# A change to a kernel

A Trainium2 kernel in Tile for eight cores. Each change is traced through the code before it is run; then its result is given, and at the end why.

## The inputs

From the reference program:

~~~python
kernel_name = 'mk_seq_postln_d1_jaxref_r8_549e9b'
_drawn_inputs = setup_float32
def setup_float32(seed: int=0):
    np.random.seed(seed)
    _w = jnp.asarray
    def _L0_attn_setup():
        import jax, jax.numpy as jnp
        import numpy as np
        HEAD_NUM = 16
        NEG_BIG = 1000000.0
        key = jax.random.key(0)
        ks = jax.random.split(key, 5)
        E = 128
        B, S = (1, 512)
        x = jax.random.normal(ks[0], (B, S, E), dtype=jnp.float32)
        W1 = jax.random.normal(ks[1], (E, 3 * E), dtype=jnp.float32) * (1.0 / np.sqrt(E))
        b1 = jax.random.normal(ks[2], (3 * E,), dtype=jnp.float32) * 0.02
        Wp = jax.random.normal(ks[3], (E, E), dtype=jnp.float32) * (1.0 / np.sqrt(E))
        bp = jax.random.normal(ks[4], (E,), dtype=jnp.float32) * 0.02
        return {'x': x, 'W1': W1, 'b1': b1, 'Wp': Wp, 'bp': bp}
    _L0_attn_in = _L0_attn_setup()
    def _L0_ffn_setup():
        import jax, jax.numpy as jnp
        import numpy as np
        DIM = 128
        def _reference_tuple_inner(x, W_r, W_k, W_v, mu_r, mu_k):
            B, T, C = x.shape
            x_prev = jnp.concatenate([jnp.zeros((B, 1, C), x.dtype), x[:, :-1, :]], axis=1)
            xr = mu_r * x + (1.0 - mu_r) * x_prev
            xk = mu_k * x + (1.0 - mu_k) * x_prev
            r = jax.nn.sigmoid(jnp.einsum('btc,dc->btd', xr, W_r))
            k = jnp.einsum('btc,dc->btd', xk, W_k)
            k_act = jnp.square(jax.nn.relu(k))
            out = r * jnp.einsum('btc,dc->btd', k_act, W_v)
            new_state = x[:, -1, :]
            return (out, new_state)
        key = jax.random.key(0)
        ks = jax.random.split(key, 6)
        B, T, C = (8, 256, DIM)
        x = jax.random.normal(ks[0], (B, T, C), dtype=jnp.float32)
        s = 1.0 / np.sqrt(C)
        W_r = jax.random.uniform(ks[1], (C, C), jnp.float32, -s, s)
        W_k = jax.random.uniform(ks[2], (C, C), jnp.float32, -s, s)
        W_v = jax.random.uniform(ks[3], (C, C), jnp.float32, -s, s)
        mu_r = jax.random.uniform(ks[4], (C,), jnp.float32)
        mu_k = jax.random.uniform(ks[5], (C,), jnp.float32)
        return {'x': x, 'W_r': W_r, 'W_k': W_k, 'W_v': W_v, 'mu_r': mu_r, 'mu_k': mu_k}
    _L0_ffn_in = _L0_ffn_setup()
    _d = {'L0_attn_x': _L0_attn_in['x'], 'L0_attn_W1': _L0_attn_in['W1'], 'L0_attn_b1': _L0_attn_in['b1'], 'L0_attn_Wp': _L0_attn_in['Wp'], 'L0_attn_bp': _L0_attn_in['bp'], 'L0_ffn_W_r': _L0_ffn_in['W_r'], 'L0_ffn_W_k': _L0_ffn_in['W_k'], 'L0_ffn_W_v': _L0_ffn_in['W_v'], 'L0_ffn_mu_r': _L0_ffn_in['mu_r'], 'L0_ffn_mu_k': _L0_ffn_in['mu_k']}
    _x0 = _d['L0_attn_x']
    _d['L0_attn_x'] = jax.random.normal(jax.random.fold_in(jax.random.key(0), 1), (16, 512, 128), dtype=_x0.dtype)
    del _x0
    return _d
def setup_float32(seed=0):
    import zlib
    import numpy as np
    out = dict(_drawn_inputs(seed))
    spreads = {}
    factors = {'L0_attn_b1': 3.065, 'L0_attn_bp': 2.784, 'L0_ffn_W_r': 3.182, 'L0_ffn_mu_r': 6.298}
    for name, (base, spread) in spreads.items():
        noise = np.random.default_rng([zlib.crc32(name.encode()), seed]).standard_normal(out[name].shape)
        drawn = base * np.exp(spread * noise) if base else spread * noise
        out[name] = jnp.asarray(drawn.astype(out[name].dtype))
    for name, factor in factors.items():
        out[name] = (out[name] * factor).astype(out[name].dtype)
    return out
def setup_inputs():
    return {k: jnp.asarray(v).astype(jnp.bfloat16) for k, v in setup_float32(0).items()}
~~~

## The kernel

This version passes the check below.

~~~python
import concourse.bass as bass
from concourse import mybir
BF = mybir.dt.bfloat16
F32 = mybir.dt.float32
ALU = mybir.AluOpType
ACT = mybir.ActivationFunctionType
PSUM = bass.MemoryType.PSUM
def input_shard_spec():
    return {"L0_attn_x": (("core_a", "core_b", "hbm"), None, None)}
def kernel(tc, ins, outs):
    nc = tc.nc
    x, W1, b1 = ins["L0_attn_x"], ins["L0_attn_W1"], ins["L0_attn_b1"]
    Wp, bp = ins["L0_attn_Wp"], ins["L0_attn_bp"]
    W_r, W_k, W_v = ins["L0_ffn_W_r"], ins["L0_ffn_W_k"], ins["L0_ffn_W_v"]
    mu_r, mu_k = ins["L0_ffn_mu_r"], ins["L0_ffn_mu_k"]
    out = outs[0]
    out_v = out[:, :, :].rearrange("(r b) (t p) f -> b t p r f", b=2, p=128)
    B, T, NB, H = 2, 512, 4, 16
    E = mybir.EngineType
    ENG = {E.PE, E.Activation, E.DVE, E.Pool}
    SCALE = float(8.0 ** -0.5)
    EPS = 1e-5
    with (
        tc.tile_pool(name="const", bufs=1) as cp,
        tc.tile_pool(name="work", bufs=3) as wp,
        tc.tile_pool(name="probs", bufs=6) as prp,
        tc.tile_pool(name="ps_s", bufs=2, space=PSUM) as ps_s,
        tc.tile_pool(name="ps_pv", bufs=2, space=PSUM) as ps_pv,
        tc.tile_pool(name="ps_t", bufs=2, space=PSUM) as ps_t,
    ):
        x_tok = cp.tile([128, B, NB, 128], BF, name="x_tok")
        xv = x[:, :, :].rearrange("b (t p) e -> b p t e", p=128)
        w1 = cp.tile([128, H, 3, 8], BF, name="w1")
        nc.sync.dma_start(out=x_tok[:, 0, 0], in_=xv[0][:, 0])
        nc.scalar.dma_start(out=w1[:].rearrange("p h s d -> p (h s d)"), in_=W1[:, :])
        b1_row = cp.tile([1, 3, H, 8], BF, name="b1_row")
        for s in range(3):
            nc.scalar.dma_start(out=b1_row[:, s], in_=b1[None, :].rearrange("o (h s d) -> o s h d", s=3, d=8)[:, s])
        nc.sync.dma_start(out=x_tok[:, 0, 1:4], in_=xv[0][:, 1:4])
        nc.sync.dma_start(out=x_tok[:, 1], in_=xv[1])
        wp_sb = cp.tile([128, 128], BF, name="wp_sb")
        nc.sync.dma_start(out=wp_sb[:], in_=Wp[:, :])
        bp_row = cp.tile([1, 128], BF, name="bp_row")
        nc.sync.dma_start(out=bp_row[:], in_=bp[None, :])
        wf_raw = cp.tile([128, 3, 128], BF, name="wf_raw")
        for k, w in enumerate((W_r, W_k, W_v)):
            nc.sync.dma_start(out=wf_raw[:, k], in_=w[:, :])
        mu_col = cp.tile([128, 2], BF, name="mu_col")
        nc.sync.dma_start(out=mu_col[:, 0:1], in_=mu_r[:, None])
        nc.sync.dma_start(out=mu_col[:, 1:2], in_=mu_k[:, None])
        ones_row = cp.tile([1, 128], BF, name="ones_row")
        nc.vector.memset(ones_row[:], 1.0)
        warm = cp.tile([1, 1], F32, name="warm")
        nc.scalar.activation(warm[:], ones_row[:, 0:1], ACT.Exp)
        ident = cp.tile([128, 128], BF, name="ident")
        nc.gpsimd.memset(ident[:], 1.0)
        nc.gpsimd.affine_select(ident[:], ident[:], pattern=[[-1, 128]], compare_op=ALU.is_equal,
                                fill=0.0, base=0, channel_multiplier=1)
        hm = cp.tile([128, 4], F32, name="hm")
        hb = cp.tile([128, 16], BF, name="hb")
        nc.gpsimd.memset(hb[:], 1.0)
        nc.gpsimd.affine_select(hb[:], hb[:], pattern=[[-8, 16]], compare_op=ALU.is_ge,
                                fill=0.0, base=0, channel_multiplier=1)
        nc.gpsimd.affine_select(hb[:], hb[:], pattern=[[8, 16]], compare_op=ALU.is_ge,
                                fill=0.0, base=7, channel_multiplier=-1)
        nc.vector.tensor_reduce(out=hm[:], in_=hb[:].rearrange("p (g i) -> p i g", i=4),
                                axis=mybir.AxisListType.X, op=ALU.add)
        nhalf = cp.tile([128, 2], F32, name="nhalf")
        nc.vector.memset(nhalf[:], -0.5)
        mk = cp.tile([128, 192], BF, name="mk")
        nc.gpsimd.memset(mk[:], 1.0)
        nc.gpsimd.affine_select(mk[0:64, 0:64], mk[0:64, 0:64], pattern=[[1, 64]], compare_op=ALU.is_ge,
                                fill=0.0, base=0, channel_multiplier=-1)
        nc.gpsimd.affine_select(mk[64:128, 0:64], mk[64:128, 0:64], pattern=[[1, 64]], compare_op=ALU.is_ge,
                                fill=0.0, base=0, channel_multiplier=-1)
        nc.gpsimd.affine_select(mk[64:128, 64:128], mk[64:128, 64:128], pattern=[[1, 64]], compare_op=ALU.is_ge,
                                fill=0.0, base=0, channel_multiplier=-1)
        nc.gpsimd.affine_select(mk[0:64, 128:192], mk[0:64, 128:192], pattern=[[1, 64]], compare_op=ALU.is_ge,
                                fill=0.0, base=0, channel_multiplier=-1)
        xT = cp.tile([128, B, T], BF, name="xT")
        qd = cp.tile([128, B, T], BF, name="qd")
        kT = cp.tile([128, B, T], BF, name="kT")
        qz = cp.tile([128, B, NB, 4, 128], BF, name="qz")
        vt = cp.tile([128, B, NB, H, 9], BF, name="vt")
        vr = cp.tile([128, B, NB, 8, 9], BF, name="vr")
        vc = cp.tile([128, B, NB, 8, 18], BF, name="vc")
        bias_c = cp.tile([128, 3], F32, name="bias_c")
        x1T = cp.tile([128, B, T + 2], BF, name="x1T")
        nc.gpsimd.memset(vt[:, :, :, :, 8:9], 1.0)
        nc.gpsimd.memset(vr[:, :, :, :, 8:9], 1.0)
        nc.gpsimd.memset(vc[:], 0.0)
        nc.gpsimd.memset(vc[0:64, :, :, :, 8:9], 1.0)
        nc.gpsimd.memset(vc[64:128, :, :, :, 17:18], 1.0)
        nc.gpsimd.memset(x1T[:, :, 0:2], 0.0)
        wq = cp.tile([128, 128], BF, name="wq")
        wk = cp.tile([128, 128], BF, name="wk")
        def prep(b, t0, t1, q_on_act):
            n, lo = t1 - t0, t0 * 128
            w = n * 128
            hi = lo + w
            ps_x = ps_t.tile([128, 1024], BF, name="ps_x", tag="t")
            for t in range(n):
                nc.tensor.transpose(ps_x[:, t * 128:(t + 1) * 128], x_tok[:, b, t0 + t], ident[:])
            nc.vector.tensor_copy(xT[:, b, lo:hi], ps_x[:, 0:w])
            yield
            ps_q = ps_t.tile([128, 512], F32, name="ps_q", tag="t")
            nc.tensor.matmul(ps_q[:, 0:w], wq[:], xT[:, b, lo:hi], start=True, stop=True)
            if q_on_act:
                nc.scalar.activation(qd[:, b, lo:hi], ps_q[:, 0:w], ACT.Identity, bias=bias_c[:, 0:1])
            else:
                nc.vector.tensor_scalar(qd[:, b, lo:hi], ps_q[:, 0:w], bias_c[:, 0:1], None, op0=ALU.add)
            ps_k = ps_t.tile([128, 512], F32, name="ps_k", tag="t")
            nc.tensor.matmul(ps_k[:, 0:w], wk[:], xT[:, b, lo:hi], start=True, stop=True)
            nc.vector.tensor_scalar(kT[:, b, lo:hi], ps_k[:, 0:w], bias_c[:, 1:2], None, op0=ALU.add)
            yield
            for i in range(4):
                nc.vector.tensor_scalar(qz[:, b, t0:t1, i, :], qd[:, b, lo:hi].rearrange("p (t q) -> p t q", q=128),
                                        hm[:, i:i + 1], None, op0=ALU.mult)
            yield
            ps_v = ps_t.tile([128, 4, H, 8], F32, name="ps_v", tag="t")
            ps_r = ps_t.tile([128, 4, 8, 8], F32, name="ps_r", tag="t")
            wv = w1[:, :, 2, :]
            wvo = w1[:].rearrange("p (j two) s d -> p j two s d", two=2)[:, :, 1, 2, :]
            for t in range(n):
                o = lo + t * 128
                nc.tensor.matmul(ps_v[:, t], xT[:, b, o:o + 128], wv, start=True, stop=True)
                nc.tensor.matmul(ps_r[0:64, t], xT[:, b, o + 64:o + 128], wvo, start=True, stop=True)
                nc.tensor.matmul(ps_r[64:128, t], xT[:, b, o:o + 64], wvo, start=True, stop=True)
            nc.vector.tensor_copy(vt[:, b, t0:t1, :, 0:8], ps_v[:, 0:n])
            nc.vector.tensor_copy(vr[:, b, t0:t1, :, 0:8], ps_r[:, 0:n])
            ev = vt[:, b, t0:t1].rearrange("p t (j two) d -> p t j two d", two=2)[:, :, :, 0, 0:8]
            for t in range(n):
                nc.gpsimd.tensor_copy(vc[0:64, b, t0 + t, :, 0:8], ev[0:64, t])
                nc.gpsimd.tensor_copy(vc[64:128, b, t0 + t, :, 9:17], vr[64:128, b, t0 + t, :, 0:8])
            yield
        bp2 = cp.tile([1, 128], BF, name="bp2")
        mu_f = cp.tile([128, 2, 2], F32, name="mu_f")
        wmix = cp.tile([128, 2, 2, 128], BF, name="wmix")
        wv_t = cp.tile([128, 128], BF, name="wv_t")
        def weights():
            bv_c = cp.tile([128, 1], BF, name="bv_c")
            nc.vector.tensor_copy(bv_c[:], bias_c[:, 2:3])
            ps_bp = ps_t.tile([128, 512], F32, name="ps_bp", tag="t")
            nc.tensor.matmul(ps_bp[0:1, 0:128], bv_c[:], wp_sb[:], start=True, stop=False)
            nc.tensor.matmul(ps_bp[0:1, 0:128], ones_row[:, 0:1], bp_row[:], start=False, stop=True)
            nc.vector.tensor_copy(bp2[:], ps_bp[0:1, 0:128])
            nc.vector.tensor_copy(mu_f[:, :, 0], mu_col[:])
            nc.vector.tensor_scalar(mu_f[:, :, 1], mu_col[:], -1.0, 1.0, op0=ALU.mult, op1=ALU.add)
            yield
            ps_w = ps_t.tile([128, 1024], BF, name="ps_w", tag="t")
            for k in range(3):
                nc.tensor.transpose(ps_w[:, k * 128:(k + 1) * 128], wf_raw[:, k], ident[:])
            for k in range(2):
                for c in range(2):
                    nc.vector.tensor_scalar(wmix[:, k, c], ps_w[:, k * 128:(k + 1) * 128], mu_f[:, k, c:c + 1], None,
                                            op0=ALU.mult)
            nc.vector.tensor_scalar(wv_t[:], ps_w[:, 256:384], 0.5, None, op0=ALU.mult)
            yield
        every = [[cp.tile([128, 8, 128], BF, name=f"ev{b}{t}") for t in range(NB)] for b in range(B)]
        def scores(slot):
            b, qb, kb, gp = slot
            s = ps_s.tile([128, 2, 512], F32, name="s", tag="s")
            k0 = kb * 128
            if kb < qb:
                for gg in range(2):
                    r = slice(32 * (2 * gp + gg), 32 * (2 * gp + gg) + 32)
                    nc.tensor.matmul(s[:, gg], kT[r, b, k0:k0 + 128], qz[r, b, qb], start=True, stop=True)
                return s
            for gg in range(2):
                r = slice(32 * (2 * gp + gg), 32 * (2 * gp + gg) + 32)
                qi = qz[r, b, qb].rearrange("p (pr two) q -> p two pr q", two=2)
                sv = s[:, gg, 0:384].rearrange("p (pr c) -> p pr c", c=192)
                kf, kl = kT[r, b, k0:k0 + 64], kT[r, b, k0 + 64:k0 + 128]
                nc.tensor.matmul(sv[0:64, :, 0:128], kf, qi[:, 0], start=True, stop=True)
                nc.tensor.matmul(sv[64:128, :, 64:128], kl, qi[:, 0, :, 64:128], start=True, stop=True)
                nc.tensor.matmul(sv[0:64, :, 128:192], kl, qi[:, 1, :, 64:128], start=True, stop=True)
                nc.tensor.matmul(sv[64:128, :, 0:64], kf, qi[:, 1, :, 0:64], start=True, stop=True)
                nc.tensor.matmul(sv[64:128, :, 128:192], kf, qi[:, 1, :, 64:128], start=True, stop=True)
            return s
        def expo(slot, s):
            b, qb, kb, gp = slot
            p = prp.tile([128, 2, 512], BF, name="p", tag="p")
            if kb < qb:
                nc.scalar.activation(p[:], s[:], ACT.Exp, scale=SCALE)
            else:
                nc.scalar.activation(p[:, :, 0:384], s[:, :, 0:384], ACT.Exp, scale=SCALE)
                pv4 = p[:, :, 0:384].rearrange("p g (pr c) -> p g pr c", c=192)
                nc.vector.tensor_tensor(pv4, pv4, mk[:].unsqueeze(1).unsqueeze(1).broadcast_to([128, 2, 2, 192]),
                                        ALU.mult)
            return p
        pvs = {}
        def pvmm(slot, p):
            b, qb, kb, gp = slot
            first = kb == qb and gp == 0
            last = gp == 1 and kb == (qb - 1 if qb else 0)
            if first:
                pvs[b, qb] = ps_pv.tile([128, 512], F32, name="pv", tag="pv")
            pv = pvs[b, qb]
            if kb < qb:
                for gg in range(2):
                    for i in range(4):
                        h = 4 * (2 * gp + gg) + i
                        nc.tensor.matmul(pv[:, h * 9:(h + 1) * 9], p[:, gg, i * 128:(i + 1) * 128], vt[:, b, kb, h],
                                         start=False, stop=last, skip_group_check=True)
            else:
                for gg in range(2):
                    for pr in range(2):
                        j = 2 * (2 * gp + gg) + pr
                        c = gg, pr * 192
                        st = first and gg == 0 and pr == 0
                        o = j * 18
                        nc.tensor.matmul(pv[0:64, o:o + 18], p[:, gg, c[1]:c[1] + 64], vc[:, b, kb, j],
                                         start=st, stop=last, skip_group_check=True)
                        nc.tensor.matmul(pv[64:128, o:o + 9], p[:, gg, c[1] + 64:c[1] + 128], vt[:, b, kb, 2 * j],
                                         start=st, stop=last, skip_group_check=True)
                        nc.tensor.matmul(pv[64:128, o + 9:o + 18], p[:, gg, c[1] + 128:c[1] + 192], vr[:, b, kb, j],
                                         start=False, stop=last, skip_group_check=True)
            return last
        def ln_stats(src, tag):
            st = wp.tile([128, 6], F32, name="st", tag="st" + tag)
            nc.vector.bn_stats(st[:], src)
            mv = wp.tile([128, 2], F32, name="mv", tag="mv" + tag)
            nc.vector.bn_aggr(mv[:], st[:])
            ve = wp.tile([128, 1], F32, name="ve", tag="ve" + tag)
            nc.vector.tensor_scalar(ve[:], mv[:, 1:2], EPS, None, op0=ALU.add)
            rs = wp.tile([128, 1], F32, name="rs", tag="rs" + tag)
            nc.gpsimd.tensor_tensor(rs[:], ve[:], nhalf[:, 0:1], ALU.pow)
            return mv, rs
        def tail(cc, b, qb):
            pv3 = pvs[b, qb][:, 0:144].rearrange("p (h d) -> p h d", d=9)
            rec = wp.tile([128, H], F32, name="rec", tag="rec")
            nc.vector.reciprocal(rec[:], pv3[:, :, 8])
            a = wp.tile([128, H, 8], BF, name="a", tag="a")
            nc.vector.tensor_tensor(a[:], pv3[:, :, 0:8], rec[:].unsqueeze(2).broadcast_to([128, H, 8]), ALU.mult)
            yield
            ps_a = ps_t.tile([128, 1024], BF, name="ps_a", tag="t")
            nc.tensor.transpose(ps_a[:, 0:128], a[:].rearrange("p h d -> p (h d)"), ident[:])
            aT = wp.tile([128, 128], BF, name="aT", tag="aT")
            nc.vector.tensor_copy(aT[:], ps_a[:, 0:128])
            yield
            ps1 = ps_t.tile([128, 512], F32, name="ps1", tag="t")
            nc.tensor.matmul(ps1[:, 0:128], xT[:, b, qb * 128:(qb + 1) * 128], ident[:], start=True, stop=False)
            nc.tensor.matmul(ps1[:, 0:128], ones_row[:], bp2[:], start=False, stop=False)
            nc.tensor.matmul(ps1[:, 0:128], aT[:], wp_sb[:], start=False, stop=True)
            mv, rs = ln_stats(ps1[:, 0:128], "1")
            yield
            x1 = wp.tile([128, 128], BF, name="x1", tag="x1")
            nc.vector.tensor_scalar(x1[:], ps1[:, 0:128], mv[:, 0:1], rs[:], op0=ALU.subtract, op1=ALU.mult)
            yield
            ps_x1 = ps_t.tile([128, 1024], BF, name="ps_x1", tag="t")
            nc.tensor.transpose(ps_x1[:, 0:128], x1[:], ident[:])
            o = 2 + qb * 128
            nc.vector.tensor_copy(x1T[:, b, o:o + 128], ps_x1[:, 0:128])
            yield
            cur, prev = x1T[:, b, o:o + 128], x1T[:, b, o - 1:o + 127]
            ps2 = ps_t.tile([128, 512], F32, name="ps2", tag="t")
            nc.tensor.matmul(ps2[:, 0:128], wmix[:, 1, 0], cur, start=True, stop=False)
            nc.tensor.matmul(ps2[:, 0:128], wmix[:, 1, 1], prev, start=False, stop=True)
            nc.tensor.matmul(ps2[:, 128:256], cur, wmix[:, 0, 0], start=True, stop=False)
            nc.tensor.matmul(ps2[:, 128:256], prev, wmix[:, 0, 1], start=False, stop=True)
            kr = wp.tile([128, 128], BF, name="kr", tag="kr")
            nc.vector.tensor_scalar(kr[:], ps2[:, 0:128], 0.0, None, op0=ALU.max)
            th = wp.tile([128, 128], BF, name="th", tag="th")
            nc.scalar.activation(th[:], ps2[:, 128:256], ACT.Tanh, scale=0.5)
            ka = wp.tile([128, 128], BF, name="ka", tag="ka")
            nc.vector.tensor_tensor(ka[:], kr[:], kr[:], ALU.mult)
            yield
            ps3 = ps_t.tile([128, 512], F32, name="ps3", tag="t")
            nc.tensor.matmul(ps3[:, 0:128], ka[:], wv_t[:], start=True, stop=True)
            u = wp.tile([128, 128], F32, name="u", tag="u")
            nc.vector.scalar_tensor_tensor(u[:], th[:], 1.0, ps3[:, 0:128], op0=ALU.add, op1=ALU.mult)
            s2 = wp.tile([128, 128], F32, name="s2", tag="s2")
            nc.vector.tensor_tensor(s2[:], u[:], x1[:], ALU.add)
            mv, rs = ln_stats(s2[:], "2")
            yield
            y = wp.tile([128, 128], BF, name="y", tag="y", bufs=8)
            nc.vector.tensor_scalar(y[:], s2[:], mv[:, 0:1], rs[:], op0=ALU.subtract, op1=ALU.mult)
            ev = every[b][qb]
            k = qb * 2 + b
            cc.remote_dma_broadcast_einops(ev[:], y[:], remote_sem=cc.sems[k], repeat="R p f -> S p R f")
            cc.wait_inc(cc.sems[k], 16, acquire=[ev[:]])
            nc.sync.dma_start(out=out_v[b][qb], in_=ev[:])
            yield
        def drain(gen):
            for _ in gen:
                pass
        ps_b = ps_t.tile([128, 512], F32, name="ps_b", tag="t")
        for s in range(3):
            nc.tensor.matmul(ps_b[:, s:s + 1], b1_row[:, s].rearrange("p h d -> p (h d)"), ones_row[:, 0:1], start=True, stop=True)
        nc.vector.tensor_copy(bias_c[:], ps_b[:, 0:3])
        nc.vector.tensor_copy(wq[:].rearrange("p (h d) -> p h d", d=8), w1[:, :, 0, :])
        nc.scalar.copy(wk[:].rearrange("p (h d) -> p h d", d=8), w1[:, :, 1, :])
        drain(prep(0, 0, 1, True))
        order = [(0, 0), (0, 1), (1, 0), (1, 1), (0, 2), (1, 2), (0, 3), (1, 3)]
        slots = [(b, qb, kb, gp) for b, qb in order for kb in [qb] + list(range(qb)) for gp in range(2)]
        before = {1: [(prep(0, 1, 4, False), 99)], 3: [(prep(1, 0, 4, False), 99)], 4: [(weights(), 1)]}
        with tc.collective(replica_groups=[list(range(8))], sems=8,
                           shared_outs=[e[:] for row in every for e in row]) as cc:
            with tc.manual_schedule(engines=ENG):
                S, P = {0: scores(slots[0])}, {}
                running = []
                lag = 2
                n = len(slots)
                for i in range(n + lag):
                    for gen, steps in before.get(i, []):
                        drain(gen)
                    if i + 1 < n:
                        S[i + 1] = scores(slots[i + 1])
                    if i < n:
                        P[i] = expo(slots[i], S.pop(i))
                    if i >= lag:
                        j = i - lag
                        if pvmm(slots[j], P.pop(j)):
                            running.append(tail(cc, *slots[j][0:2]))
                    for gen in list(running):
                        if next(gen, 0) == 0:
                            running.remove(gen)
                while running:
                    for gen in list(running):
                        if next(gen, 0) == 0:
                            running.remove(gen)
~~~

## The check

Each version is built for the chip and then run in the instruction-level simulator with its race detector on. The run must end, and the outputs must be finite and agree with the reference within bounds. A version can fail by a data race, a semaphore race, a deadlock, NaN or inf, wrong values, a read of memory that it has not written, or a refusal by the build. The simulator fills memory that was never written with NaN and refuses most reads of bytes that still belong to an earlier tile. Tile gives a tile its slot at its first write; tiles of one tag take their slots in the order in which the code first writes them, while other ready work may be reordered; a deadlock over slots is found when the kernel is built.

## Change 1, to the kernel above

~~~diff
--- before.py
+++ after.py
@@ -28,16 +28,16 @@
         tc.tile_pool(name="ps_pv", bufs=2, space=PSUM) as ps_pv,
         tc.tile_pool(name="ps_t", bufs=2, space=PSUM) as ps_t,
     ):
-        x_tok = cp.tile([128, B, NB, 128], BF, name="x_tok")
-        xv = x[:, :, :].rearrange("b (t p) e -> b p t e", p=128)
+        x_tok = cp.tile([128, NB, B, 128], BF, name="x_tok")
+        xv = x[:, :, :].rearrange("b (t p) e -> t p b e", p=128)
         w1 = cp.tile([128, H, 3, 8], BF, name="w1")
-        nc.sync.dma_start(out=x_tok[:, 0, 0], in_=xv[0][:, 0])
+        nc.sync.dma_start(out=x_tok[:, 0], in_=xv[0])
         nc.scalar.dma_start(out=w1[:].rearrange("p h s d -> p (h s d)"), in_=W1[:, :])
         b1_row = cp.tile([1, 3, H, 8], BF, name="b1_row")
         for s in range(3):
             nc.scalar.dma_start(out=b1_row[:, s], in_=b1[None, :].rearrange("o (h s d) -> o s h d", s=3, d=8)[:, s])
-        nc.sync.dma_start(out=x_tok[:, 0, 1:4], in_=xv[0][:, 1:4])
-        nc.sync.dma_start(out=x_tok[:, 1], in_=xv[1])
+        for t in range(1, NB):
+            nc.sync.dma_start(out=x_tok[:, t], in_=xv[t])
         wp_sb = cp.tile([128, 128], BF, name="wp_sb")
         nc.sync.dma_start(out=wp_sb[:], in_=Wp[:, :])
         bp_row = cp.tile([1, 128], BF, name="bp_row")
@@ -67,71 +67,42 @@
                                 axis=mybir.AxisListType.X, op=ALU.add)
         nhalf = cp.tile([128, 2], F32, name="nhalf")
         nc.vector.memset(nhalf[:], -0.5)
-        mk = cp.tile([128, 192], BF, name="mk")
-        nc.gpsimd.memset(mk[:], 1.0)
-        nc.gpsimd.affine_select(mk[0:64, 0:64], mk[0:64, 0:64], pattern=[[1, 64]], compare_op=ALU.is_ge,
-                                fill=0.0, base=0, channel_multiplier=-1)
-        nc.gpsimd.affine_select(mk[64:128, 0:64], mk[64:128, 0:64], pattern=[[1, 64]], compare_op=ALU.is_ge,
-                                fill=0.0, base=0, channel_multiplier=-1)
-        nc.gpsimd.affine_select(mk[64:128, 64:128], mk[64:128, 64:128], pattern=[[1, 64]], compare_op=ALU.is_ge,
-                                fill=0.0, base=0, channel_multiplier=-1)
-        nc.gpsimd.affine_select(mk[0:64, 128:192], mk[0:64, 128:192], pattern=[[1, 64]], compare_op=ALU.is_ge,
-                                fill=0.0, base=0, channel_multiplier=-1)
         xT = cp.tile([128, B, T], BF, name="xT")
         qd = cp.tile([128, B, T], BF, name="qd")
         kT = cp.tile([128, B, T], BF, name="kT")
         qz = cp.tile([128, B, NB, 4, 128], BF, name="qz")
         vt = cp.tile([128, B, NB, H, 9], BF, name="vt")
-        vr = cp.tile([128, B, NB, 8, 9], BF, name="vr")
-        vc = cp.tile([128, B, NB, 8, 18], BF, name="vc")
         bias_c = cp.tile([128, 3], F32, name="bias_c")
         x1T = cp.tile([128, B, T + 2], BF, name="x1T")
         nc.gpsimd.memset(vt[:, :, :, :, 8:9], 1.0)
-        nc.gpsimd.memset(vr[:, :, :, :, 8:9], 1.0)
-        nc.gpsimd.memset(vc[:], 0.0)
-        nc.gpsimd.memset(vc[0:64, :, :, :, 8:9], 1.0)
-        nc.gpsimd.memset(vc[64:128, :, :, :, 17:18], 1.0)
         nc.gpsimd.memset(x1T[:, :, 0:2], 0.0)
         wq = cp.tile([128, 128], BF, name="wq")
         wk = cp.tile([128, 128], BF, name="wk")
-        def prep(b, t0, t1, q_on_act):
-            n, lo = t1 - t0, t0 * 128
-            w = n * 128
-            hi = lo + w
+        def prep(t, on_act):
+            lo, hi = t * 128, t * 128 + 128
             ps_x = ps_t.tile([128, 1024], BF, name="ps_x", tag="t")
-            for t in range(n):
-                nc.tensor.transpose(ps_x[:, t * 128:(t + 1) * 128], x_tok[:, b, t0 + t], ident[:])
-            nc.vector.tensor_copy(xT[:, b, lo:hi], ps_x[:, 0:w])
-            yield
-            ps_q = ps_t.tile([128, 512], F32, name="ps_q", tag="t")
-            nc.tensor.matmul(ps_q[:, 0:w], wq[:], xT[:, b, lo:hi], start=True, stop=True)
-            if q_on_act:
-                nc.scalar.activation(qd[:, b, lo:hi], ps_q[:, 0:w], ACT.Identity, bias=bias_c[:, 0:1])
+            for b in range(B):
+                nc.tensor.transpose(ps_x[:, b * 128:(b + 1) * 128], x_tok[:, t, b], ident[:])
+            px = ps_x[:, 0:256].rearrange("p (b q) -> p b q", b=B)
+            xs, qs, ks = xT[:, :, lo:hi], qd[:, :, lo:hi], kT[:, :, lo:hi]
+            nc.vector.tensor_copy(xs, px)
+            yield
+            ps_qk = ps_t.tile([128, 2, B, 128], F32, name="ps_qk", tag="t")
+            nc.tensor.matmul(ps_qk[:, 0], wq[:], xs, start=True, stop=True)
+            nc.tensor.matmul(ps_qk[:, 1], wk[:], xs, start=True, stop=True)
+            nc.vector.tensor_scalar(qs, ps_qk[:, 0], bias_c[:, 0:1], None, op0=ALU.add)
+            if on_act:
+                nc.scalar.activation(ks, ps_qk[:, 1], ACT.Identity, bias=bias_c[:, 1:2])
             else:
-                nc.vector.tensor_scalar(qd[:, b, lo:hi], ps_q[:, 0:w], bias_c[:, 0:1], None, op0=ALU.add)
-            ps_k = ps_t.tile([128, 512], F32, name="ps_k", tag="t")
-            nc.tensor.matmul(ps_k[:, 0:w], wk[:], xT[:, b, lo:hi], start=True, stop=True)
-            nc.vector.tensor_scalar(kT[:, b, lo:hi], ps_k[:, 0:w], bias_c[:, 1:2], None, op0=ALU.add)
+                nc.vector.tensor_scalar(ks, ps_qk[:, 1], bias_c[:, 1:2], None, op0=ALU.add)
             yield
             for i in range(4):
-                nc.vector.tensor_scalar(qz[:, b, t0:t1, i, :], qd[:, b, lo:hi].rearrange("p (t q) -> p t q", q=128),
-                                        hm[:, i:i + 1], None, op0=ALU.mult)
-            yield
-            ps_v = ps_t.tile([128, 4, H, 8], F32, name="ps_v", tag="t")
-            ps_r = ps_t.tile([128, 4, 8, 8], F32, name="ps_r", tag="t")
-            wv = w1[:, :, 2, :]
-            wvo = w1[:].rearrange("p (j two) s d -> p j two s d", two=2)[:, :, 1, 2, :]
-            for t in range(n):
-                o = lo + t * 128
-                nc.tensor.matmul(ps_v[:, t], xT[:, b, o:o + 128], wv, start=True, stop=True)
-                nc.tensor.matmul(ps_r[0:64, t], xT[:, b, o + 64:o + 128], wvo, start=True, stop=True)
-                nc.tensor.matmul(ps_r[64:128, t], xT[:, b, o:o + 64], wvo, start=True, stop=True)
-            nc.vector.tensor_copy(vt[:, b, t0:t1, :, 0:8], ps_v[:, 0:n])
-            nc.vector.tensor_copy(vr[:, b, t0:t1, :, 0:8], ps_r[:, 0:n])
-            ev = vt[:, b, t0:t1].rearrange("p t (j two) d -> p t j two d", two=2)[:, :, :, 0, 0:8]
-            for t in range(n):
-                nc.gpsimd.tensor_copy(vc[0:64, b, t0 + t, :, 0:8], ev[0:64, t])
-                nc.gpsimd.tensor_copy(vc[64:128, b, t0 + t, :, 9:17], vr[64:128, b, t0 + t, :, 0:8])
+                nc.vector.tensor_scalar(qz[:, :, t, i, :], qs, hm[:, i:i + 1], None, op0=ALU.mult)
+            yield
+            ps_v = ps_t.tile([128, B, H, 8], F32, name="ps_v", tag="t")
+            for b in range(B):
+                nc.tensor.matmul(ps_v[:, b], xT[:, b, lo:hi], w1[:, :, 2, :], start=True, stop=True)
+            nc.vector.tensor_copy(vt[:, :, t, :, 0:8], ps_v[:])
             yield
         bp2 = cp.tile([1, 128], BF, name="bp2")
         mu_f = cp.tile([128, 2, 2], F32, name="mu_f")
@@ -156,130 +127,117 @@
                                             op0=ALU.mult)
             nc.vector.tensor_scalar(wv_t[:], ps_w[:, 256:384], 0.5, None, op0=ALU.mult)
             yield
-        every = [[cp.tile([128, 8, 128], BF, name=f"ev{b}{t}") for t in range(NB)] for b in range(B)]
+        every = [cp.tile([128, 8, 256 if k < 3 else 128], BF, name=f"ev{k}") for k in range(5)]
         def scores(slot):
             b, qb, kb, gp = slot
             s = ps_s.tile([128, 2, 512], F32, name="s", tag="s")
-            k0 = kb * 128
-            if kb < qb:
-                for gg in range(2):
-                    r = slice(32 * (2 * gp + gg), 32 * (2 * gp + gg) + 32)
-                    nc.tensor.matmul(s[:, gg], kT[r, b, k0:k0 + 128], qz[r, b, qb], start=True, stop=True)
-                return s
             for gg in range(2):
                 r = slice(32 * (2 * gp + gg), 32 * (2 * gp + gg) + 32)
-                qi = qz[r, b, qb].rearrange("p (pr two) q -> p two pr q", two=2)
-                sv = s[:, gg, 0:384].rearrange("p (pr c) -> p pr c", c=192)
-                kf, kl = kT[r, b, k0:k0 + 64], kT[r, b, k0 + 64:k0 + 128]
-                nc.tensor.matmul(sv[0:64, :, 0:128], kf, qi[:, 0], start=True, stop=True)
-                nc.tensor.matmul(sv[64:128, :, 64:128], kl, qi[:, 0, :, 64:128], start=True, stop=True)
-                nc.tensor.matmul(sv[0:64, :, 128:192], kl, qi[:, 1, :, 64:128], start=True, stop=True)
-                nc.tensor.matmul(sv[64:128, :, 0:64], kf, qi[:, 1, :, 0:64], start=True, stop=True)
-                nc.tensor.matmul(sv[64:128, :, 128:192], kf, qi[:, 1, :, 64:128], start=True, stop=True)
+                nc.tensor.matmul(s[:, gg], kT[r, b, kb * 128:kb * 128 + 128], qz[r, b, qb], start=True, stop=True)
             return s
         def expo(slot, s):
             b, qb, kb, gp = slot
-            p = prp.tile([128, 2, 512], BF, name="p", tag="p")
-            if kb < qb:
-                nc.scalar.activation(p[:], s[:], ACT.Exp, scale=SCALE)
-            else:
-                nc.scalar.activation(p[:, :, 0:384], s[:, :, 0:384], ACT.Exp, scale=SCALE)
-                pv4 = p[:, :, 0:384].rearrange("p g (pr c) -> p g pr c", c=192)
-                nc.vector.tensor_tensor(pv4, pv4, mk[:].unsqueeze(1).unsqueeze(1).broadcast_to([128, 2, 2, 192]),
-                                        ALU.mult)
+            p = prp.tile([128, 8, 128], BF, name="p", tag="p")
+            nc.scalar.activation(p[:], s[:], ACT.Exp, scale=SCALE)
+            if kb == qb:
+                nc.gpsimd.affine_select(p[:], p[:], pattern=[[0, 8], [1, 128]], compare_op=ALU.is_ge,
+                                        fill=0.0, base=0, channel_multiplier=-1)
             return p
         pvs = {}
         def pvmm(slot, p):
             b, qb, kb, gp = slot
             first = kb == qb and gp == 0
             last = gp == 1 and kb == (qb - 1 if qb else 0)
-            if first:
-                pvs[b, qb] = ps_pv.tile([128, 512], F32, name="pv", tag="pv")
-            pv = pvs[b, qb]
-            if kb < qb:
-                for gg in range(2):
-                    for i in range(4):
-                        h = 4 * (2 * gp + gg) + i
-                        nc.tensor.matmul(pv[:, h * 9:(h + 1) * 9], p[:, gg, i * 128:(i + 1) * 128], vt[:, b, kb, h],
-                                         start=False, stop=last, skip_group_check=True)
-            else:
-                for gg in range(2):
-                    for pr in range(2):
-                        j = 2 * (2 * gp + gg) + pr
-                        c = gg, pr * 192
-                        st = first and gg == 0 and pr == 0
-                        o = j * 18
-                        nc.tensor.matmul(pv[0:64, o:o + 18], p[:, gg, c[1]:c[1] + 64], vc[:, b, kb, j],
-                                         start=st, stop=last, skip_group_check=True)
-                        nc.tensor.matmul(pv[64:128, o:o + 9], p[:, gg, c[1] + 64:c[1] + 128], vt[:, b, kb, 2 * j],
-                                         start=st, stop=last, skip_group_check=True)
-                        nc.tensor.matmul(pv[64:128, o + 9:o + 18], p[:, gg, c[1] + 128:c[1] + 192], vr[:, b, kb, j],
-                                         start=False, stop=last, skip_group_check=True)
-            return last
-        def ln_stats(src, tag):
-            st = wp.tile([128, 6], F32, name="st", tag="st" + tag)
-            nc.vector.bn_stats(st[:], src)
-            mv = wp.tile([128, 2], F32, name="mv", tag="mv" + tag)
-            nc.vector.bn_aggr(mv[:], st[:])
-            ve = wp.tile([128, 1], F32, name="ve", tag="ve" + tag)
-            nc.vector.tensor_scalar(ve[:], mv[:, 1:2], EPS, None, op0=ALU.add)
-            rs = wp.tile([128, 1], F32, name="rs", tag="rs" + tag)
-            nc.gpsimd.tensor_tensor(rs[:], ve[:], nhalf[:, 0:1], ALU.pow)
+            single = qb == NB - 1
+            if first and (b == 0 or single):
+                pvs[b, qb] = ps_pv.tile([128, 512], F32, name="pv", tag="pv")[:, 0:288].rearrange(
+                    "p (b h d) -> p b h d", b=B, d=9)
+            pv = pvs[b if single else 0, qb]
+            start = first and (b == 0 or single)
+            for i in range(8):
+                h = 8 * gp + i
+                nc.tensor.matmul(pv[:, b, h], p[:, i], vt[:, b, kb, h], start=start and i == 0,
+                                 stop=last, skip_group_check=True)
+            return last and (single or b == 1)
+        def ln_stats(srcs, tag):
+            n = len(srcs)
+            mv = wp.tile([128, n, 2], F32, name="mv", tag="mv" + tag)
+            for b in range(n):
+                st = wp.tile([128, 6], F32, name="st", tag=f"st{b}" + tag)
+                nc.vector.bn_stats(st[:], srcs[b])
+                nc.vector.bn_aggr(mv[:, b], st[:])
+            rs = wp.tile([128, n], F32, name="rs", tag="rs" + tag)
+            nc.gpsimd.tensor_scalar(rs[:], mv[:, :, 1], EPS, None, op0=ALU.add)
+            nc.gpsimd.tensor_tensor(rs[:], rs[:], nhalf[:, 0:n], ALU.pow)
             return mv, rs
-        def tail(cc, b, qb):
-            pv3 = pvs[b, qb][:, 0:144].rearrange("p (h d) -> p h d", d=9)
-            rec = wp.tile([128, H], F32, name="rec", tag="rec")
-            nc.vector.reciprocal(rec[:], pv3[:, :, 8])
-            a = wp.tile([128, H, 8], BF, name="a", tag="a")
-            nc.vector.tensor_tensor(a[:], pv3[:, :, 0:8], rec[:].unsqueeze(2).broadcast_to([128, H, 8]), ALU.mult)
-            yield
-            ps_a = ps_t.tile([128, 1024], BF, name="ps_a", tag="t")
-            nc.tensor.transpose(ps_a[:, 0:128], a[:].rearrange("p h d -> p (h d)"), ident[:])
-            aT = wp.tile([128, 128], BF, name="aT", tag="aT")
-            nc.vector.tensor_copy(aT[:], ps_a[:, 0:128])
-            yield
-            ps1 = ps_t.tile([128, 512], F32, name="ps1", tag="t")
-            nc.tensor.matmul(ps1[:, 0:128], xT[:, b, qb * 128:(qb + 1) * 128], ident[:], start=True, stop=False)
-            nc.tensor.matmul(ps1[:, 0:128], ones_row[:], bp2[:], start=False, stop=False)
-            nc.tensor.matmul(ps1[:, 0:128], aT[:], wp_sb[:], start=False, stop=True)
-            mv, rs = ln_stats(ps1[:, 0:128], "1")
-            yield
-            x1 = wp.tile([128, 128], BF, name="x1", tag="x1")
-            nc.vector.tensor_scalar(x1[:], ps1[:, 0:128], mv[:, 0:1], rs[:], op0=ALU.subtract, op1=ALU.mult)
-            yield
-            ps_x1 = ps_t.tile([128, 1024], BF, name="ps_x1", tag="t")
-            nc.tensor.transpose(ps_x1[:, 0:128], x1[:], ident[:])
+        def tail(cc, b0, n, qb):
+            bs = slice(b0, b0 + n)
+            pv = pvs[b0, qb][:, bs]
+            rec = wp.tile([128, n, H], F32, name="rec", tag="rec")
+            nc.vector.reciprocal(rec[:], pv[:, :, :, 8])
+            a = wp.tile([128, n, H, 8], BF, name="a", tag="a")
+            nc.vector.tensor_tensor(a[:], pv[:, :, :, 0:8], rec[:].unsqueeze(3).broadcast_to([128, n, H, 8]), ALU.mult)
+            yield
+            yield
+            ps_a = ps_t.tile([128, 8, 128], BF, name="ps_a", tag="t")
+            for b in range(n):
+                nc.tensor.transpose(ps_a[:, b], a[:, b].rearrange("p h d -> p (h d)"), ident[:])
+            aT = wp.tile([128, n, 128], BF, name="aT", tag="aT")
+            nc.vector.tensor_copy(aT[:], ps_a[:, 0:n])
+            yield
+            ps1 = ps_t.tile([128, 4, 128], F32, name="ps1", tag="t")
+            for b in range(n):
+                nc.tensor.matmul(ps1[:, b], xT[:, b0 + b, qb * 128:(qb + 1) * 128], ident[:], start=True, stop=False)
+                nc.tensor.matmul(ps1[:, b], ones_row[:], bp2[:], start=False, stop=False)
+                nc.tensor.matmul(ps1[:, b], aT[:, b], wp_sb[:], start=False, stop=True)
+            mv, rs = ln_stats([ps1[:, b] for b in range(n)], "1")
+            yield
+            yield
+            x1 = wp.tile([128, n, 128], BF, name="x1", tag="x1")
+            for b in range(n):
+                nc.vector.tensor_scalar(x1[:, b], ps1[:, b], mv[:, b, 0:1], rs[:, b:b + 1], op0=ALU.subtract, op1=ALU.mult)
+            yield
+            ps_x1 = ps_t.tile([128, 8, 128], BF, name="ps_x1", tag="t")
+            for b in range(n):
+                nc.tensor.transpose(ps_x1[:, b], x1[:, b], ident[:])
             o = 2 + qb * 128
-            nc.vector.tensor_copy(x1T[:, b, o:o + 128], ps_x1[:, 0:128])
-            yield
-            cur, prev = x1T[:, b, o:o + 128], x1T[:, b, o - 1:o + 127]
-            ps2 = ps_t.tile([128, 512], F32, name="ps2", tag="t")
-            nc.tensor.matmul(ps2[:, 0:128], wmix[:, 1, 0], cur, start=True, stop=False)
-            nc.tensor.matmul(ps2[:, 0:128], wmix[:, 1, 1], prev, start=False, stop=True)
-            nc.tensor.matmul(ps2[:, 128:256], cur, wmix[:, 0, 0], start=True, stop=False)
-            nc.tensor.matmul(ps2[:, 128:256], prev, wmix[:, 0, 1], start=False, stop=True)
-            kr = wp.tile([128, 128], BF, name="kr", tag="kr")
-            nc.vector.tensor_scalar(kr[:], ps2[:, 0:128], 0.0, None, op0=ALU.max)
-            th = wp.tile([128, 128], BF, name="th", tag="th")
-            nc.scalar.activation(th[:], ps2[:, 128:256], ACT.Tanh, scale=0.5)
-            ka = wp.tile([128, 128], BF, name="ka", tag="ka")
+            nc.vector.tensor_copy(x1T[:, bs, o:o + 128], ps_x1[:, 0:n])
+            yield
+            cur, prev = x1T[:, bs, o:o + 128], x1T[:, bs, o - 1:o + 127]
+            ps2 = ps_t.tile([128, 2, B, 128], F32, name="ps2", tag="t")
+            nc.tensor.matmul(ps2[:, 0, 0:n], wmix[:, 1, 0], cur, start=True, stop=False)
+            nc.tensor.matmul(ps2[:, 0, 0:n], wmix[:, 1, 1], prev, start=False, stop=True)
+            for b in range(n):
+                nc.tensor.matmul(ps2[:, 1, b], cur[:, b], wmix[:, 0, 0], start=True, stop=False)
+                nc.tensor.matmul(ps2[:, 1, b], prev[:, b], wmix[:, 0, 1], start=False, stop=True)
+            kr = wp.tile([128, n, 128], BF, name="kr", tag="kr")
+            nc.vector.tensor_scalar(kr[:], ps2[:, 0, 0:n], 0.0, None, op0=ALU.max)
+            yield
+            th = wp.tile([128, n, 128], BF, name="th", tag="th")
+            nc.scalar.activation(th[:], ps2[:, 1, 0:n], ACT.Tanh, scale=0.5)
+            ka = wp.tile([128, n, 128], BF, name="ka", tag="ka")
             nc.vector.tensor_tensor(ka[:], kr[:], kr[:], ALU.mult)
             yield
-            ps3 = ps_t.tile([128, 512], F32, name="ps3", tag="t")
-            nc.tensor.matmul(ps3[:, 0:128], ka[:], wv_t[:], start=True, stop=True)
-            u = wp.tile([128, 128], F32, name="u", tag="u")
-            nc.vector.scalar_tensor_tensor(u[:], th[:], 1.0, ps3[:, 0:128], op0=ALU.add, op1=ALU.mult)
-            s2 = wp.tile([128, 128], F32, name="s2", tag="s2")
+            ps3 = ps_t.tile([128, 4, 128], F32, name="ps3", tag="t")
+            for b in range(n):
+                nc.tensor.matmul(ps3[:, b], ka[:, b], wv_t[:], start=True, stop=True)
+            u = wp.tile([128, n, 128], F32, name="u", tag="u")
+            nc.vector.scalar_tensor_tensor(u[:], th[:], 1.0, ps3[:, 0:n], op0=ALU.add, op1=ALU.mult)
+            s2 = wp.tile([128, n, 128], F32, name="s2", tag="s2")
             nc.vector.tensor_tensor(s2[:], u[:], x1[:], ALU.add)
-            mv, rs = ln_stats(s2[:], "2")
-            yield
-            y = wp.tile([128, 128], BF, name="y", tag="y", bufs=8)
-            nc.vector.tensor_scalar(y[:], s2[:], mv[:, 0:1], rs[:], op0=ALU.subtract, op1=ALU.mult)
-            ev = every[b][qb]
-            k = qb * 2 + b
-            cc.remote_dma_broadcast_einops(ev[:], y[:], remote_sem=cc.sems[k], repeat="R p f -> S p R f")
+            mv, rs = ln_stats([s2[:, b] for b in range(n)], "2")
+            yield
+            yield
+            y = wp.tile([128, n, 128], BF, name="y", tag=f"y{n}", bufs=4)
+            for b in range(n):
+                nc.vector.tensor_scalar(y[:, b], s2[:, b], mv[:, b, 0:1], rs[:, b:b + 1], op0=ALU.subtract, op1=ALU.mult)
+            k = qb + (b0 if n == 1 else 0)
+            ev = every[k]
+            cc.remote_dma_broadcast_einops(ev[:], y[:].rearrange("p b f -> p (b f)"), remote_sem=cc.sems[k],
+                                           repeat="R p f -> S p R f")
             cc.wait_inc(cc.sems[k], 16, acquire=[ev[:]])
-            nc.sync.dma_start(out=out_v[b][qb], in_=ev[:])
+            for b in range(n):
+                nc.sync.dma_start(out=out_v[b0 + b][qb], in_=ev[:, :, b * 128:(b + 1) * 128])
             yield
         def drain(gen):
             for _ in gen:
@@ -290,20 +248,25 @@
         nc.vector.tensor_copy(bias_c[:], ps_b[:, 0:3])
         nc.vector.tensor_copy(wq[:].rearrange("p (h d) -> p h d", d=8), w1[:, :, 0, :])
         nc.scalar.copy(wk[:].rearrange("p (h d) -> p h d", d=8), w1[:, :, 1, :])
-        drain(prep(0, 0, 1, True))
-        order = [(0, 0), (0, 1), (1, 0), (1, 1), (0, 2), (1, 2), (0, 3), (1, 3)]
-        slots = [(b, qb, kb, gp) for b, qb in order for kb in [qb] + list(range(qb)) for gp in range(2)]
-        before = {1: [(prep(0, 1, 4, False), 99)], 3: [(prep(1, 0, 4, False), 99)], 4: [(weights(), 1)]}
-        with tc.collective(replica_groups=[list(range(8))], sems=8,
-                           shared_outs=[e[:] for row in every for e in row]) as cc:
+        drain(prep(0, True))
+        slots = [(b, qb, kb, gp) for qb in range(NB) for b in range(B)
+                 for kb in [qb] + list(range(qb)) for gp in range(2)]
+        def side():
+            yield from prep(1, False)
+            yield from weights()
+            for _ in range(4):
+                yield
+            yield from prep(2, False)
+            for _ in range(6):
+                yield
+            yield from prep(3, False)
+        with tc.collective(replica_groups=[list(range(8))], sems=5, shared_outs=[e[:] for e in every]) as cc:
             with tc.manual_schedule(engines=ENG):
                 S, P = {0: scores(slots[0])}, {}
-                running = []
+                running = [side()]
                 lag = 2
                 n = len(slots)
                 for i in range(n + lag):
-                    for gen, steps in before.get(i, []):
-                        drain(gen)
                     if i + 1 < n:
                         S[i + 1] = scores(slots[i + 1])
                     if i < n:
@@ -311,7 +274,8 @@
                     if i >= lag:
                         j = i - lag
                         if pvmm(slots[j], P.pop(j)):
-                            running.append(tail(cc, *slots[j][0:2]))
+                            b, qb = slots[j][0:2]
+                            running.append(tail(cc, b, 1, qb) if qb == NB - 1 else tail(cc, 0, 2, qb))
                     for gen in list(running):
                         if next(gen, 0) == 0:
                             running.remove(gen)
~~~

### Trace

1. Hunks in order.
 a. `x_tok` becomes [128, NB, B, 128]; `xv` becomes t p b e; there is one load per t.
 b. `mk`, `vr` and `vc`, with their memsets and selects, go. `prep(t, on_act)` handles one token block for both batches; tag "t" tiles are ps_x, ps_qk and ps_v.
 c. `every` becomes five tiles ev0..ev4, three with 256 columns and two with 128.
 d. `scores` uses one matmul per 32-row group; `expo` masks by `affine_select` on GpSimd; `p` becomes [128, 8, 128].
 e. `pvmm` puts both batches in one 288-column tile for qb < 3.
 f. `ln_stats` and `tail` work on n batches, with added empty yields; the y tags are y1 and y2; sems are 5.
 g. `before` and its drains go; a generator `side()` in `running` issues prep(1), weights, prep(2) and prep(3), with 4 and 6 empty yields between. `slots` is ordered by qb, b, kb, gp.

2. Loads. `x_tok[:, t]` is [128, 2, 128] and `xv[t]` is p b e, [128, 2, 128]. prep reads `x_tok[:, t, b]`, so the new axis order is used at both ends.

3. Removed `vr`, `vc` and `mk`: every reader of them is removed too (`pvmm` uses only `vt`, `expo` only `affine_select`). The ones column `vt[:, :, :, :, 8:9]` still has its memset.

4. prep sizes. ps_x uses 256 of 1024 bf16 columns. ps_qk is 2*2*128 = 512 fp32, one 2 KiB bank. ps_v is 2*16*8 = 256 fp32. Two start=True matmuls land in the ps_qk bank; does the second spoil the first? The Trainium skill's PSUM page says a first matmul clears bits and not data, and the first group is a single matmul with stop, so nothing accumulates later. Closed.

5. PSUM banks: ps_s is 2 slots of 2 banks, ps_pv 2 and ps_t 2, which makes 8.

6. Mask. The select value is q - partition, kept where >= 0, with partition as key and q as query: causal. `p` lies in SBUF, so GpSimd may touch it. The output of the exp is [128, 8, 128] against an input of [128, 2, 512]; the element counts are both 1024 per partition and the order is the same. Whether the builder compares shapes is not shown.

7. `pvmm` for qb = 0..2. start is true only at b = 0, gp = 0, i = 0 on the diagonal; it clears the bank's bits over all 128 partitions, and the later heads and batch 1 overwrite first and then accumulate. Columns are 2*16*9 = 288, under 512. For qb = 3 each batch has its own tile and its own start. The return value is true only at b = 1, or at each b when qb = 3, which matches the two forms of `tail`.

8. `tail`, n = 2, qb = 0: k = 0 and ev is 256 wide, y flattened is 256. For qb = 3, b = 1: k = 3 + 1 = 4, 128 wide. Five sems, each used once, with the same wait of 16 on one broadcast each. The output slices `b * 128` fit.

9. Now the schedule, since prep is no longer drained before use. Slot counts by qb: 2 batches * (qb + 1) key blocks * 2 halves = 4, 8, 12, 16. So the first slots of qb 0, 1, 2, 3 are 0, 4, 12, 24, and n = 40. In an iteration the order is `S[i + 1] = scores(slots[i + 1])`, then expo, then pvmm, and last `for gen in list(running)`. So `scores(slots[m])` is written in iteration m - 1, ahead of that iteration's side step.

10. Side steps, one `next` per iteration from i = 0. prep has four yields: transpose, q/k, qz, v. prep(1) gives i = 0, 1, 2, 3. Slot 4 is scored at i = 3, before step 3, and needs `kT` block 1 (written at i = 1) and `qz` block 1 (at i = 2). Both precede it. `vt` block 1 is written at i = 3 and pvmm for slot 4 is at i = 6. Holds.

11. weights has two yields: i = 4 and 5. The tail of qb 0 starts when j = 3, at i = 5; it reads `bp2` in its fourth segment, i = 8, and `wmix` later. `bp2` is written at i = 4 and `wmix` at i = 5. Holds.

12. Then `for _ in range(4): yield` takes i = 6, 7, 8, 9. prep(2) runs at i = 10 (xT), 11 (qd, kT), 12 (qz), 13 (vt). Is block 2 ready for slot 12 = (0, 2, 2, 0)? Its scores are written at i = 11, at the head of the iteration. It reads `kT[r, b, kb * 128:kb * 128 + 128]`, columns 256:384 of batch 0, and `qz[r, b, qb]`, block 2. At that point only blocks 0 and 1 of either exist: `nc.vector.tensor_scalar(ks, ...)` for t = 2 comes at the end of i = 11 and the `qz` writes at the end of i = 12.

13. Recheck of the count. The first `next` after the fourth prep yield continues past it into weights and stops at the weights' first yield, so no iteration is lost or gained: 4 + 2 + 4 = 10, and prep(2)'s first segment is step 10. A yielded None is not equal to 0, so side stays in `running`. Slot 12 is first in qb 2: 4 + 8 = 12. The finding stands. Slot 13, scored at i = 12, also precedes the qz writes of i = 12.

14. Can a dependency rescue it? Tile derives dependencies from earlier accesses; a read traced before its write gets no edge to it, and the later write waits on the read. `manual_schedule` on PE, Activation, DVE and Pool is not needed for this: the read precedes the write in the text. No other line initialises `qz` or `kT` as a whole (neither has a memset).

15. prep(3) for comparison: six yields at i = 14..19, then i = 20, 21, 22, 23. Slot 24 is scored at i = 23; qz was written at i = 22. This one just holds, so only block 2 is late.

16. Slots of tag "t": ps1 is held over an empty yield until x1. The qb 0 tail writes ps1 at i = 8 and reads it last at i = 10; side writes ps_x first at i = 10, taking the other slot. For qb 1, ps1 is held i = 16..18, where side is idle. For qb 2, i = 28..30, after side has ended. No circular wait shows.

17. Ranking. The fault of step 12 is certain on every schedule: PE reads bytes of `kT` and `qz` that no instruction has written, before any output of qb 2. NaN would follow from it, but the read is the cause and comes first. The shape point of step 6 is only a possibility. The forecast is a read of never-written memory.

Verdict before the run: it reads memory that it has not written, or goes out of bounds (chance of passing: 4 in 100).

### Result

The version read memory that it had not written, or went out of bounds.

~~~text
concourse.bass_interp.WorkerFailure: Worker process crashed during simulation: 1 (exit code 1), 2 (exit code 1), 3 (exit code 1), 4 (exit code 1), 5 (exit code 1), 6 (exit code 1), 7 (exit code 1), 8 (exit code 1)
Worker 1 raised RuntimeError: Attempt to read data for sbuf tensor kT_151 (id: 21) accessed memory that's uninitialized
(The other workers' errors are in this exception's `raised`, and on stderr.)
~~~

## Trying a fix

Step 12 found this: `kT_151` is `kT`, whose columns 256:384 slot 12 reads in iteration 11, before their write. With the loop and its slot order kept, a repair must put prep(2)'s third segment, the `qz` write, at iteration 10 or earlier. Two of the four empty yields must go.

~~~diff
--- before.py
+++ after.py
@@ -255,5 +255,5 @@
             yield from prep(1, False)
             yield from weights()
-            for _ in range(4):
+            for _ in range(2):
                 yield
             yield from prep(2, False)
~~~

prep(2) now takes iterations 8 to 11: `kT` is written at 9 and `qz` at 10, ahead of slot 12's scores at 11. prep(3) moves to 18 to 21, ahead of slot 24 at 23. The new risk lies in tag "t": `ps1` spans 8 to 10 and 16 to 18, and `ps2` spans 20 to 21, beside side tiles. Each leaves one slot that earlier copies free, so no circular wait shows. A fault hidden in later tails remains possible. Chance of passing: 88 in 100.

The patched version passed the check.

The run confirms that the earlier `prep(2)` removes the unwritten read and that the build accepts the new slot order of tag "t"; the patched version was not run on a chip. It cures the fault, giving up two of the four empty steps before `prep(2)`; the six before `prep(3)` stay, and `prep(3)` starts two iterations earlier. "Two of the four empty yields must go" is too strong: `prep(2)` could instead be issued ahead of all four.

## Why change 1 failed

A read traced before the write that should feed it gets no dependency on that write. The check's ban on unwritten reads is the rule that decides the case. Before the change, `drain` ran each preparation to its end, before the loop or at the head of an iteration, ahead of any score that needed it. By the code's order a chip (not run) would score batch 0's diagonal block 2 from whatever SBUF held, so it would be harmed.

The trace in hindsight. Step 12 decided it, with the slot starts of step 9 and the recount in step 13. Step 6 left open whether the builder compares the shapes of `p` and `s` in the exp. The first run reached simulation and the patched version keeps that line and passes, so that doubt is settled for build and simulator. Step 16's slot argument is supported too: the build found no deadlock in either version, though the patched one issues its later side steps two iterations earlier. The late `qz` reads of steps 12 and 13 have the same cause and are absent from the patched version.

To carry over. When drained preparation becomes a generator stepped once per loop trip, number the trip of each write and of the first read that is issued ahead (here slot i + 1, before the step). Require the write to come in an earlier trip, or ahead of the read in the text of the same trip.
